# A change to a kernel

A Trainium2 kernel in raw Bass. Each change is traced through the code before it is run; then its result is given, and at the end why.

## The inputs

The reference program's inputs, by name, type and shape:

~~~text
L0_attn_x: float32 [2, 2048, 256]
L0_attn_W_attn: float32 [256, 768]
L0_attn_b_attn: float32 [768]
L0_attn_W_proj: float32 [256, 256]
L0_attn_b_proj: float32 [256]
L0_attn_omega: float32 [16, 128]
L0_ffn_Wg: float32 [4, 256]
L0_ffn_bg: float32 [4]
L0_ffn_Wi: float32 [1024, 256]
L0_ffn_Wo: float32 [256, 1024]
L0_ffn_A: float32 [4, 4, 256]
L0_ffn_B: float32 [4, 1024, 4]
L0_c: float32 [2, 256]
L0_wmod: float32 [256, 1536]
~~~

## The kernel

This version passes the check below. Parts that the changes do not touch are left out, as marked.

~~~python
from contextlib import ExitStack
import concourse.bass as bass
from concourse import mybir
P = 128
B, SEQ, C = 2, 2048, 256
H, DH, M = 16, 16, 128
F, E, R = 1024, 4, 4
T = 512
NT = T // P
KT = C // P
FT = F // P
NB = B * SEQ // T
BLOCKS_PER_ROW = SEQ // T
PAIRS = H // 2
GROUP = 4
GROUPS = H // GROUP
VA = P // GROUP
PAIR_ROWS = 2 * DH
XROWS = 3 * PAIR_ROWS + 4
LORA = E * R
LROWS = 96
LOGIT_ROW = 96
EPS_LN = 1e-5
EPS_DEN = 1e-6 * M
Q_SCALE = DH ** -0.5
TILES = 6
PAD = -3.0e38
AHEAD = {0: 1, 1: 1, 2: 2, 3: 1, 5: 1, 6: 1, 7: 1, 8: 1, 9: 2, 10: 1}
assert sum(AHEAD.values()) == 2 * TILES
QK_MOVES = (slice(0, 2), slice(2, 3), slice(3, 4))
ATTN_LOADS = 8
LATE_LOADS = 5 + E
ALU = mybir.AluOpType
ACT = mybir.ActivationFunctionType
AX = mybir.AxisListType
F32 = mybir.dt.float32
F32R = mybir.dt.float32r
CONSTS = {"ident": P, "causal": P, "headsum": VA, "prio": E}
class Signal:
    def __init__(self, sem, per):
        self.sem, self.per = sem, per
    def at(self, n, c):
        return n * self.per + c
def wait(eng, signal, n, c):
    eng.wait_ge(signal.sem, signal.at(n, c))
def build(nc, x, w_attn, b_attn, w_proj, b_proj, omega, wg, bg, wi, wo, lora_a, lora_b, cond, wmod,
          consts, norm_rows, out, parts_out, norms_out):
    ctx = ExitStack()
    with ctx:
        def sb(name, shape, dt=F32):
            return ctx.enter_context(nc.sbuf_tensor(name, shape, dt))
        def sig(name, per=0):
            return Signal(ctx.enter_context(nc.semaphore(name)), per)
# ... lines 54 to 87 left out
        xq = sb("xq", [XROWS, 2, PAIRS, T], F32R)
        v_ones = sb("v_ones", [P, NT, H, VA])
        phq = sb("phq", [P, 2, GROUP, T])
        phkT = sb("phkT", [P, 2, 2, T])
        am_phk = sb("am_phk", [P, 3, GROUP, T])
        am = am_phk[:, 0]
        prod_sb = sb("prod_sb", [P, NT, 2, P])
        s_sb = sb("s_sb", [P, NT, P])
        oT_sb = s_sb
        state = sb("state", [P, 2, GROUPS, P])
        den, rden = sb("den", [P, NT, GROUP]), sb("rden", [P, NT, GROUP])
        tg = sb("tg", [P, 2, 2 * C])
        low1, low2 = norm_r[0:LROWS], norm_l[0:LROWS]
# ... lines 101 to 121 left out
        gate_tmp = [am_phk[:, 1, 2 + q].rearrange("p (b c) -> p b c", b=B) for q in range(2)]
        wp = flat(s_sb[:]).rearrange("p (k c) -> p k c", k=KT)
        ga_rows = prod_sb[:, 1:3].rearrange("p b k m -> p b (k m)")
        lora_raw = prod_sb[:, 0, 0, :].rearrange("p (t e r) -> p t e r", t=FT, e=E)
        s_rep = tg[:].rearrange("p b n -> p (b n)")[:, 0:KT * B * P].rearrange("p (k b m) -> p k b m", k=KT, b=B)
        def bank(name):
            return ctx.enter_context(nc.psum_tensor(name, [P, 512], F32))
        ring = [bank(f"ring{i}") for i in range(4)]
        pa = [bank("pa0"), bank("pa1")]
        prod = ctx.enter_context(nc.psum_tensor("prod", [P, NT, 2, P], F32))
        pb = [prod[:, 2 * b:2 * b + 2].rearrange("p c k m -> p (c k m)") for b in range(2)]
        qk_bank = [pa[0], pa[1], ring[2], ring[3]]
        z_bank = [ring[3], ring[1], ring[0], ring[2]]
        score_bank = lambda q, a: (pa if q else pb)[a]
        proj_bank = lambda tile: pb[tile % 2] if tile < 2 * TILES else ring[tile % 4]
        ld_cond, ld_x, ld_const = sig("ld_cond"), sig("ld_x"), sig("ld_const")
        ld_mod = [sig("ld_mod0"), sig("ld_mod1")]
        ld_attn, ld_late, ld_low = sig("ld_attn"), sig("ld_late"), sig("ld_low")
        om_parts, om_moved = sig("om_parts"), sig("om_moved")
        set_const, set_silu, set_wa, set_mod = (sig("set_" + x) for x in ("const", "silu", "wa", "mod"))
        set_gate = [sig("set_ga"), sig("set_gb")]
        set_act, mods_ps, gates_ps, set_pool = sig("set_act"), sig("mods_ps"), sig("gates_ps"), sig("set_pool")
        wp_done = sig("wp_done")
        bias_gated = sig("bias_gated")
        late_pe, late_vec, late_act = sig("late_pe"), sig("late_vec"), sig("late_act")
        x_loaded, tok_free = sig("x_loaded", 16), sig("tok_free", 1)
        ln1_vec, ln1_pool, hn_ready = sig("ln1_vec", 10), sig("ln1_pool", 2), sig("hn_ready", 4)
        hT_ps, hT_r, hT_parts = sig("hT_ps", 2), sig("hT_r", 4), sig("hT_parts", 2)
        qk_ps, sq_ready = sig("qk_ps", 4), sig("sq_ready", 4)
        qk_split = sig("qk_split", 4)
        norm_mm, norm_full, norm_split = sig("norm_mm", 1), sig("norm_full", 1), sig("norm_split", 1)
        qk_out = [sig(name, 2 * 16) for name in ("q_out", "k0_out", "k1_out")]
        norm_out = sig("norm_out", 2 * 16)
        moved, moved_late = sig("moved", 10 * 16), sig("moved_late", 3 * 16)
        v_ps, v_done = sig("v_ps", 2), sig("v_done", 2)
        proj_ps, exp_done = sig("proj_ps", PAIRS * TILES), sig("exp_done", PAIRS * TILES)
        a_ps, am_done = sig("a_ps", H), sig("am_done", H)
        prod_ps, d_ps = sig("prod_ps", GROUPS), sig("d_ps", GROUPS)
        copied = [sig("copied0", GROUPS), sig("copied1", GROUPS)]
        s_step, read_ps = sig("s_step", (NT + 1) * GROUPS), sig("read_ps", GROUPS)
        oT_added, o_ps, y_step = sig("oT_added", GROUPS), sig("o_ps", GROUPS), sig("y_step", 3 * GROUPS)
        mod2_set, mod1_set, mod2c_set = sig("mod2_set", 1), sig("mod1_set", 1), sig("mod2c_set", 1)
        yT_ps, yT_done, prj_ps = sig("yT_ps", 2), sig("yT_done", 2), sig("prj_ps", 2)
        xr_loaded, xr_biased, x2_step = sig("xr_loaded", 16), sig("xr_biased", 1), sig("x2_step", 2)
        ln2_vec, ln2_pool = sig("ln2_vec", 10), sig("ln2_pool", 2)
        h2n_ready = [sig("h2n_vec", 2), sig("h2n_act", 2)]
        h2_ps = sig("h2_ps", 2)
        h2_full, h2_r, h2_parts = [sig("h2_full0", 1), sig("h2_full1", 1)], sig("h2_r", 2), sig("h2_parts", 2)
        lg_ps, lg_done, lt_ps = sig("lg_ps", 1), sig("lg_done", 1), sig("lt_ps", 1)
        low_high, low_split, low_masked = sig("low_high", 1), sig("low_split", 1), sig("low_masked", 2)
        rt, rt_exp, mask_ps = sig("rt", 24), sig("rt_exp", 1), sig("mask_ps", 2)
        rho_ps, rho_done = sig("rho_ps", 1), sig("rho_done", 1)
        z1_ps, r1_done, z2_ps = sig("z1_ps", FT), sig("r1_done", FT), sig("z2_ps", FT)
        r2_done, g_sum, g_high, g_low = (sig(name, FT) for name in ("r2_done", "g_sum", "g_high", "g_low"))
        wo_mm, fin = sig("wo_mm", FT), sig("fin", 2)
        scaled = sig("scaled", NT)
        out_done = sig("out_done", 32)
        x_rows = x.rearrange("b (n t p) c -> (b n) p t c", p=P, t=NT)
        out_rows = out.rearrange("b (n t p) c -> (b n) p t c", p=P, t=NT)
        def block_rows(rows, n):
            return rows[n] if isinstance(n, int) else rows[bass.ds(n, 1)].rearrange("o p t c -> p (o t) c")
        def over_tiles(row, k):
            return row.rearrange("p (o w) -> p o w", o=1).broadcast_to([P, k, row.shape[1]])
        def last_bc(ap, k):
            return ap.broadcast_to([ap.shape[0], ap.shape[1], k])
        block = ctx.enter_context(nc.Block())
        @block.sync
        def _(sp):
            def move(dst, src):
                return sp.dma_start(dst.bitcast(F32), src.bitcast(F32))
            def load(signal, *pairs):
                for dst, src in pairs:
                    sp.dma_start(dst, src, allow_slow_non_contiguous=True).then_inc(signal.sem, 16)
            row_bc = lambda ap, w: ap.rearrange("(o c) -> o c", o=1).broadcast_to([P, w])
            load(ld_cond, *((cT[:, k, :], cond[:, k * P:(k + 1) * P].rearrange("b p -> p b")) for k in range(KT)))
            load(ld_x, (tok[:], x_rows[0]))
            load(ld_const, (const[:], consts))
            for half, w in enumerate((slice(0, 2 * C), slice(2 * C, 6 * C))):
                load(ld_mod[half], *((wmod_raw[half][k], wmod[k * P:(k + 1) * P, w]) for k in range(KT)))
            load(ld_attn, (om_f, omega), (nrow_f, norm_rows),
# ... lines 202 to 227 left out
            def front_moves(n):
                def send(k):
                    tiles = QK_MOVES[k]
                    wait(sp, qk_split, n, tiles.stop)
                    for part, src in enumerate((qk_r, qk_l)):
                        sp.dma_start(parts_out[part, tiles].rearrange("j p t -> p j t"),
                                     src[:, tiles, :].bitcast(F32)).then_inc(qk_out[k].sem, 16)
                def fetch(k, signal):
                    wait(sp, qk_out[k], n, 32)
                    tiles = QK_MOVES[k]
                    kind, first = tiles.start // 2, tiles.start % 2 * (PAIRS // 2)
                    pairs = slice(first, first + (tiles.stop - tiles.start) * (PAIRS // 2))
                    for copy, part in enumerate((0, 0, 1)):
                        src = parts_out[part, tiles].rearrange("j (i r) t -> r (j i) t", r=PAIR_ROWS)
                        sp.dma_start(xq[copy * PAIR_ROWS:(copy + 1) * PAIR_ROWS, kind, pairs].bitcast(F32),
                                     src).then_inc(signal.sem, 16)
# ... lines 244 to 252 left out
                for part in range(2):
                    row = 3 * PAIR_ROWS + 2 * part
                    for a in range(2):
                        src = norms_out[part].rearrange("(j r) t -> r j t", r=VA)[a * GROUP:(a + 1) * GROUP]
                        sp.dma_start(xq[row + a:row + a + 1].rearrange("o k (f i) t -> o (k f) i t", f=2).bitcast(F32),
                                     src.rearrange("i j t -> j i t").rearrange("(o j) i t -> o j i t", o=1))\
                            .then_inc(moved.sem, 16)
                fetch(2, moved_late)
            def ffn_stores(n):
                dst = block_rows(out_rows, n)
                for b in range(2):
                    wait(sp, fin, n, b + 1)
                    sp.dma_start(dst[:, 2 * b:2 * b + 2, :],
                                 tg[:, b, :].rearrange("p (t c) -> p t c", t=2)).then_inc(out_done.sem, 16)
# ... lines 267 to 276 left out
        def _(pe):
            def split3(dst, w_r, w_l, v_r, v_l, first, last, shared=False):
                pe.matmul(dst, w_r, v_r, start=first, stop=False, skip_group_check=shared)
                pe.matmul(dst, w_l, v_r, start=False, stop=False, skip_group_check=shared)
                return pe.matmul(dst, w_r, v_l, start=False, stop=last, skip_group_check=shared)
# ... lines 282 to 294 left out
            def setup_gates():
                for which, dst in ((2, pb[0]), (5, pb[1])):
                    for b in range(B):
                        for k in range(KT):
                            mm = pe.matmul(dst[:, b * C:(b + 1) * C], s_rep[:, k, b, :],
                                           wmod_raw[1][k][:, (which - 2) * C:(which - 1) * C],
                                           start=k == 0, stop=k == KT - 1)
                    mm.then_inc(gates_ps.sem, 1)
            def transpose1(n):
                wait(pe, hn_ready, n, NT)
                for k in range(KT):
                    for t in range(NT):
                        mm = pe.transpose(ring[k][:, t * P:(t + 1) * P], tok[:, t, k * P:(k + 1) * P], ident)
                    mm.then_inc(hT_ps.sem, 1)
            def qk(n, j, ks=range(KT)):
                for k in ks:
                    if j == 0:
                        wait(pe, hT_parts, n, k + 1)
                    w = slice(j * P, (j + 1) * P)
                    mm = split3(qk_bank[j][:], wa_r[:, k, w], wa_l[:, k, w], h_r[:, k, :], h_l[:, k, :],
                                k == 0, k == KT - 1)
                if KT - 1 in ks:
                    mm.then_inc(qk_ps.sem, 1)
            def norms(n):
                wait(pe, sq_ready, n, 4)
                for j in range(4):
                    mm = pe.matmul(ring[0][j * VA:(j + 1) * VA, :], headsum, qk_sq[:, j, :], start=True, stop=True)
                mm.then_inc(norm_mm.sem, 1)
            def values(n):
                for t in range(NT):
                    dst = pb[t // 2][:, t % 2 * C:(t % 2 + 1) * C]
                    tt = slice(t * P, (t + 1) * P)
                    for k in range(KT):
                        mm = split3(dst, h_r[:, k, tt], h_l[:, k, tt],
                                    wa_r[:, k, 2 * C:3 * C], wa_l[:, k, 2 * C:3 * C], k == 0, k == KT - 1)
                    if t % 2:
                        mm.then_inc(v_ps.sem, 1)
# ... lines 332 to 363 left out
            def features(n, p, tiles=range(TILES)):
                for k in tiles:
                    tile = p * TILES + k
                    dst = proj_bank(tile)
                    if tile == 0:
                        wait(pe, moved, n, moved.per)
                    if tile == PAIRS // 2 * TILES:
                        wait(pe, moved_late, n, moved_late.per)
                    if 2 <= tile < 2 * TILES:
                        wait(pe, exp_done, n, tile - 1)
                    if tile >= 2 * TILES + 4:
                        wait(pe, exp_done, n, tile - 3)
                    if k < 4:
                        mm = pe.matmul(dst[:], omega_x[:, k // 2 * M:(k // 2 + 1) * M], xq[:, k % 2, p, :],
                                       start=True, stop=True)
                    else:
                        for c in range(2):
                            t = (2 * (k - 4) + c) * P
                            mm = pe.matmul(dst[:, c * 2 * M:(c + 1) * 2 * M], xq[:, 1, p, t:t + P], omega_x[:],
                                           start=True, stop=True)
                    mm.then_inc(proj_ps.sem, 1)
            def scores(n, q, a):
                if q:
                    wait(pe, exp_done, n, q * TILES + 2 * a + 2)
                if q == 0:
                    wait(pe, exp_done, n, 2 * TILES)
                if q == 1:
                    wait(pe, scaled, n, 2 * a + 2)
                if q > 1:
                    wait(pe, am_done, n, 2 * (q - 1) + a + 1)
                for c in range(NT):
                    tt = slice(c * P, (c + 1) * P)
                    mm = pe.matmul(score_bank(q, a)[:, tt], phkT[:, q % 2, a, tt],
                                   phq[:, q // 2 % 2, 2 * (q % 2) + a, tt], start=True, stop=True)
                mm.then_inc(a_ps.sem, 1)
            def products(n, gr):
                if gr == 0:
                    wait(pe, v_done, n, 2)
                else:
                    wait(pe, y_step, n, 3 * gr)
                wait(pe, am_done, n, GROUP * (gr + 1))
                wait(pe, exp_done, n, 2 * TILES * (gr + 1))
                for j in range(GROUP):
                    rows = slice(j * VA, (j + 1) * VA)
                    for c in range(NT):
                        both = am_phk[:, 0:2 + gr % 2:1 + gr % 2, j, c * P:(c + 1) * P]
                        mm = pe.matmul(prod[rows, c], v_ones[:, c, GROUP * gr + j, :], both, start=True, stop=True)
                mm.then_inc(prod_ps.sem, 1)
            def state_transpose(n, gr):
                for c in range(NT):
                    if c % 2 == 0:
                        wait(pe, copied[c // 2], n, gr + 1)
                    mm = pe.transpose(prod[:, c, 1, :], prod_sb[:, c, 1, :], ident)
                mm.then_inc(d_ps.sem, 1)
            def state_reads(n, gr):
                wait(pe, s_step, n, (NT + 1) * (gr + 1))
                for j in range(GROUP):
                    rows = slice(j * VA, (j + 1) * VA)
                    for c in range(NT):
                        mm = pe.matmul(prod[rows, c, 1, :], s_sb[:, c, rows], phq[:, gr % 2, j, c * P:(c + 1) * P],
                                       start=True, stop=True)
                mm.then_inc(read_ps.sem, 1)
            def out_transpose(n, gr):
                wait(pe, oT_added, n, gr + 1)
                for c in range(NT):
                    mm = pe.transpose(prod[:, c, 0, :], oT_sb[:, c, :], ident)
                mm.then_inc(o_ps.sem, 1)
            def attend(n, front_next):
                scores(n, 0, 0)
                scores(n, 0, 1)
                features(n, 2, range(4))
                scores(n, 1, 0)
                features(n, 2, range(4, TILES))
                scores(n, 1, 1)
                features(n, 3, range(4))
                for gr in range(GROUPS):
                    more = gr + 1 < GROUPS
                    q = 2 * gr + 2
                    products(n, gr)
                    if q + 1 < PAIRS:
                        features(n, q + 1, range(4, TILES))
                    if more:
                        scores(n, q, 0)
                    elif front_next:
                        qk(n + 1, 0, [0])
                        qk(n + 1, 1, [0])
                    state_transpose(n, gr)
                    if more:
                        scores(n, q, 1)
                        scores(n, q + 1, 0)
                    elif front_next:
                        qk(n + 1, 0, [1])
                        qk(n + 1, 1, [1])
                        qk(n + 1, 2, [0])
                    state_reads(n, gr)
                    if q + 2 < PAIRS:
# ... lines 460 to 472 left out
            def y_transpose(n):
                wait(pe, y_step, n, 3 * GROUPS)
                for k in range(KT):
                    for t in range(NT):
                        mm = pe.transpose(ring[k][:, t * P:(t + 1) * P], y[:, t, k * P:(k + 1) * P], ident)
                    mm.then_inc(yT_ps.sem, 1)
# ... lines 479 to 491 left out
            def base(n, f, ks=range(KT)):
                if f >= 4:
                    wait(pe, r2_done, n, f - 3)
                w = slice(f * P, (f + 1) * P)
                for k in ks:
                    if f == 0:
                        wait(pe, h2_parts, n, k + 1)
                    split3(z_bank[f % 4][:], wi_r[:, k, w], wi_l[:, k, w], h_r[:, k, :], h_l[:, k, :], k == 0, False)
            def ffn_head(n, front_next):
# ... lines 501 to 514 left out
                base(n, 0, [1])
                rows = slice(LOGIT_ROW, LOGIT_ROW + E)
                for t in range(NT):
                    mm = pe.transpose(pa[0][:, t * E:(t + 1) * E], lg[rows, t * P:(t + 1) * P], ident[rows, rows])
                mm.then_inc(lt_ps.sem, 1)
                base(n, 1)
# ... lines 521 to 525 left out
            def masks(n):
                for src, need, dst in ((mk1, 18, pa[1]), (mk2, 21, pa[0])):
                    wait(pe, rt, n, need)
                    for t in range(NT):
                        mm = pe.transpose(dst[0:LROWS, t * P:(t + 1) * P], src[:, t, :], ident)
                    mm.then_inc(mask_ps.sem, 1)
            def ratio(n):
                for t in range(NT):
                    mm = pe.transpose(pa[1][:, t * P:(t + 1) * P], r2[:, 0, t * P:(t + 1) * P], ident)
                mm.then_inc(rho_ps.sem, 1)
            def experts(n, front_next):
# ... lines 537 to 539 left out
                for f in range(FT + 3):
                    if f < FT:
                        if f == 0:
                            wait(pe, low_masked, n, 1)
                        w = slice(f * P, (f + 1) * P)
                        pe.matmul(z_bank[f % 4][:], lora_w[:, w], low1, start=False,
                                  stop=True).then_inc(z1_ps.sem, 1)
                    if f == 0:
                        wait(pe, rt, n, 22)
# ... lines 549 to 551 left out
                    if 1 <= f <= FT:
                        if f == 1:
                            wait(pe, low_masked, n, 2)
                        wait(pe, r1_done, n, f)
                        w = slice((f - 1) * P, f * P)
                        pe.matmul(z_bank[(f - 1) % 4][:], lora_w[:, w], low2, start=False, stop=True,
                                  skip_group_check=True).then_inc(z2_ps.sem, 1)
                    if front_next:
                        for _ in range(AHEAD.get(f, 0)):
                            features(n + 1, tile // TILES, [tile % TILES])
                            tile += 1
                    if f >= 3:
# ... lines 564 to 567 left out
                        for t in range(NT):
                            tt = slice(t * P, (t + 1) * P)
                            mm = split3(pa[t // 2][:, t % 2 * C:(t % 2 + 1) * C], g_r[:, k % 3, tt], g_l[:, k % 3, tt],
                                        wo_r[:, k, :], wo_l[:, k, :], k == 0 and t % 2 == 0, k == FT - 1, True)
                        mm.then_inc(wo_mm.sem, 1)
            pe.wait_ge(ld_const.sem, 16)
# ... lines 574 to 610 left out
            with pe.Fori(0, NB - 1) as i:
                attend(i, True)
                after_attend(i, True)
            attend(NB - 1, False)
            after_attend(NB - 1, False)
        @block.scalar
        def _(act):
            def setup():
                act.wait_ge(ld_cond.sem, 16 * KT)
                act.activation(sT[:], cT[:], ACT.Exp, scale=-1.0).then_inc(set_act.sem, 1)
                act.wait_ge(ld_attn.sem, 16 * ATTN_LOADS)
                act.activation(qk_bias[:], qk_bias[:], ACT.Copy, scale=Q_SCALE).then_inc(set_act.sem, 1)
            def front_hT(n):
                wait(act, mod1_set, n, 1)
                for k in range(KT):
                    wait(act, hT_ps, n, k + 1)
                    for dst in (h_f, h_r):
                        act.activation(dst[:, k, :], ring[k][:], ACT.Identity, bias=mod1_now[:, KT + k:KT + k + 1],
                                       scale=mod1_now[:, k:k + 1]).then_inc(hT_r.sem, 1)
            def front_qk(n, j):
                wait(act, qk_ps, n, j + 1)
                act.activation(qk_r[:, j, :], qk_bank[j][:], ACT.Identity,
                               bias=qk_bias[:, j:j + 1])
                act.activation(qk_sq[:, j, :], qk_bank[j][:], ACT.Square,
                               bias=qk_bias[:, j:j + 1]).then_inc(sq_ready.sem, 1)
            def front_norm(n):
                wait(act, norm_mm, n, 1)
                act.activation(norm_r[:], ring[0][:], ACT.Copy).then_inc(norm_full.sem, 1)
            def setup_late():
                for q in range(4):
                    act.wait_ge(late_pe.sem, q + 1)
                    w = slice(q % 2 * T, (q % 2 + 1) * T)
                    act.activation(wi_r[:, q // 2, w], ring[q][:], ACT.Copy).then_inc(late_act.sem, 1)
                for q in range(4):
                    act.wait_ge(late_pe.sem, 5 + q)
                    act.activation(wo_r[:, 2 * q:2 * q + 2, :].rearrange("p t c -> p (t c)"), (*pa, *pb)[q][:],
                                   ACT.Copy).then_inc(late_act.sem, 1)
                act.wait_ge(late_pe.sem, 9)
                act.activation(low_t[:].rearrange("p k m -> p (k m)"), ring[0][:, 0:KT * P],
                               ACT.Copy).then_inc(late_act.sem, 1)
                for half in range(2):
                    act.wait_ge(late_pe.sem, 10 + half)
                    act.activation(lora_w[:, half * T:(half + 1) * T], ring[1 + half][0:LROWS, :],
                                   ACT.Copy).then_inc(late_act.sem, 1)
            def features(n, q, tiles):
                for k in tiles:
                    tile = q * TILES + k
                    wait(act, proj_ps, n, tile + 1)
                    slot = q // 2 % 2
                    if k >= 4:
                        c = 2 * (k - 4) * P
                        dst = am_phk[:, 1 + slot, 2 * (q % 2):2 * (q % 2) + 2, c:c + 2 * P]\
                            .rearrange("p a (c m) -> p c a m", c=2)
                        src = proj_bank(tile)[:].rearrange("p (c a m) -> p c a m", c=2, a=2)
                    else:
                        dst = (phq[:, slot, 2 * (q % 2) + k // 2, :], phkT[:, q % 2, k // 2, :])[k % 2]
                        src = proj_bank(tile)[:]
                    act.activation(dst, src, ACT.Exp).then_inc(exp_done.sem, 1)
            def attend(n, front_next):
                features(n, 2, range(TILES))
                for gr in range(GROUPS):
                    ahead = 2 * gr + 3
                    if ahead < PAIRS:
                        features(n, ahead, range(4))
                    wait(act, prod_ps, n, gr + 1)
                    act.activation(prod_sb[:, 0:2].rearrange("p c k m -> p (c k m)"), pb[0],
                                   ACT.Copy).then_inc(copied[0].sem, 1)
                    if ahead < PAIRS:
                        features(n, ahead, range(4, TILES))
                    if ahead + 1 < PAIRS:
                        features(n, ahead + 1, range(TILES))
                    if front_next and gr == GROUPS - 2:
                        front_hT(n + 1)
            def y_copy(n):
                for k in range(KT):
                    wait(act, yT_ps, n, k + 1)
                    act.activation(yT[:, k, :], ring[k][:], ACT.Copy).then_inc(yT_done.sem, 1)
            def ffn(n, front_next):
                wait(act, ln2_pool, n, 2)
                for t in range(2, NT):
                    act.activation(tok[:, t, :], xr[:, t, :], ACT.Identity, bias=shift[:, t:t + 1],
                                   scale=rstd[:, t:t + 1]).then_inc(h2n_ready[1].sem, 1)
                wait(act, mod2c_set, n, 1)
                wait(act, h2_ps, n, 1)
                act.activation(h_f[:, 0, :], ring[3][:], ACT.Identity, bias=mod2_cols[:, KT:KT + 1],
                               scale=mod2_cols[:, 0:1]).then_inc(h2_full[0].sem, 1)
                for k in range(KT):
                    wait(act, h2_full[k], n, 1)
                    act.activation(h_r[:, k, :], h_f[:, k, :], ACT.Copy).then_inc(h2_r.sem, 1)
                wait(act, lg_ps, n, 1)
                act.activation(lg, ring[2][:], ACT.Copy).then_inc(lg_done.sem, 1)
                if front_next:
                    for signal in qk_out:
                        wait(act, signal, n + 1, 32)
                act.activation(low, ring[2][0:LROWS, :], ACT.Copy).then_inc(low_high.sem, 1)
                wait(act, rt, n, 10)
                act.activation(exo[:], ex[:], ACT.Exp).then_inc(rt_exp.sem, 1)
                tile = 0
                for f in range(FT + 3):
                    if f < FT:
                        wait(act, z1_ps, n, f + 1)
                        if f >= 4:
# ... lines 713 to 735 left out
            def after_attend(n, front_next):
                if front_next:
                    front_qk(n + 1, 0)
                    front_qk(n + 1, 1)
                y_copy(n)
                if front_next:
                    front_qk(n + 1, 2)
                    front_qk(n + 1, 3)
                    front_norm(n + 1)
                ffn(n, front_next)
            with act.Fori(0, NB - 1) as i:
                attend(i, True)
                after_attend(i, True)
            attend(NB - 1, False)
            after_attend(NB - 1, False)
        @block.vector
        def _(dve):
            def chain(signal):
                count = [0]
                def step(ins):
                    count[0] += 1
                    ins.then_inc(signal.sem, 1)
                    dve.wait_ge(signal.sem, count[0])
                return step
            def setup_constants():
                for tile, value in ((neg_half[:], -0.5), (state[:], 0.0),
                                    (v_ones[:, :, :, DH:VA], 1.0)):
                    dve.memset(tile, value).then_inc(set_const.sem, 1)
                dve.memset(omega_x[:].bitcast(F32), 0.0).then_inc(om_parts.sem, 1)
            def setup_silu():
                step = chain(set_silu)
                c_col, s_col = (ap[:].rearrange("p k b -> p (k b)") for ap in (cT, sT))
                dve.wait_ge(set_act.sem, 1)
                step(dve.tensor_scalar(ex[:, 0, 0:KT * B], s_col, 1.0, None, ALU.add))
                step(dve.reciprocal(exo[:, 0, 0:KT * B], ex[:, 0, 0:KT * B]))
                step(dve.tensor_tensor(s_col, c_col, exo[:, 0, 0:KT * B], ALU.mult))
                step(dve.tensor_copy(s_rep.rearrange("p k b m -> p (k b) m"),
                                     last_bc(sT[:].rearrange("p k (b o) -> p (k b) o", o=1), P)))
            mod_step = chain(set_mod)
            def setup_mods(step):
                dve.wait_ge(mods_ps.sem, step + 1)
                mods = pa[0][:, 0:8 * B].rearrange("p (m b) -> p b m", b=B)[:, :, 4 * step:4 * step + 4]
                dst = (mod1, mod2)[step][:, :, (0, 2 * C)[step]:]
                mod_step(dve.tensor_scalar(dst[:, :, 0:KT], mods[:, :, 0:KT], 1.0, None, ALU.add))
                mod_step(dve.tensor_copy(dst[:, :, KT:2 * KT], mods[:, :, KT:2 * KT]))
                if step == 0:
                    dve.tensor_copy(mod1_now[:], mod1[:, 0, :]).then_inc(mod1_set.sem, 1)
            def setup_attention():
                dve.wait_ge(ld_attn.sem, 16 * ATTN_LOADS)
                dve.tensor_copy(om_r[:], om_f).then_inc(om_parts.sem, 1)
                dve.tensor_copy(nrow_r[:], nrow_f).then_inc(om_parts.sem, 1)
                qk, v = slice(0, 2 * C), slice(2 * C, 3 * C)
                for k in range(KT):
                    dve.tensor_scalar(wa_r[:, k, qk], wa_raw[k][:, qk], Q_SCALE, None, ALU.mult).then_inc(set_wa.sem, 1)
# ... lines 790 to 799 left out
            def setup_gates():
                for q, dst in enumerate((ga_rows, mod2[:, :, 0:C])):
                    step = chain(set_gate[q])
                    raw = pb[q].rearrange("p (b c) -> p b c", b=B)
                    half_sign, twice_abs = gate_tmp
                    dve.wait_ge(gates_ps.sem, q + 1)
                    step(dve.tensor_scalar(half_sign, raw, 0.0, 0.5, ALU.is_ge, ALU.subtract))
                    step(dve.scalar_tensor_tensor(twice_abs, raw, 4.0, half_sign, ALU.mult, ALU.mult))
                    step(dve.scalar_tensor_tensor(dst, twice_abs, 0.5, half_sign, ALU.max, ALU.mult))
            def row_of(mod, n):
                row = n // BLOCKS_PER_ROW
                return mod[:, row, :] if isinstance(n, int) else \
                    mod[:, bass.ds(row, 1), :].rearrange("p o c -> p (o c)")
            def aggregate(n, vec):
                for t in range(NT):
                    dve.bn_aggr(mv[:, t, :], stats[:, t, :]).then_inc(vec.sem, 1)
                wait(dve, vec, n, 2 * NT)
                dve.tensor_scalar(var_eps[:], mv[:, :, 1], EPS_LN, None, ALU.add).then_inc(vec.sem, 1)
                dve.tensor_scalar(neg_mean[:], mv[:, :, 0], -1.0, None, ALU.mult).then_inc(vec.sem, 1)
            def normalize_apply(n, src, pool, ready):
                wait(dve, pool, n, 1)
                for t in range(NT if src is tok else 2):
                    dve.tensor_scalar(tok[:, t, :], src[:, t, :], mv[:, t, 0:1], rstd[:, t:t + 1],
                                      ALU.subtract, ALU.mult).then_inc(ready.sem, 1)
            def ln1_stats(n, first):
                if first:
                    dve.wait_ge(ld_x.sem, 16)
                else:
                    wait(dve, x_loaded, n - 1, 16)
                for t in range(NT):
                    dve.bn_stats(stats[:, t, :], tok[:, t, :]).then_inc(ln1_vec.sem, 1)
                wait(dve, ln1_vec, n, NT)
                if not first:
                    dve.tensor_copy(mod1_now[:], row_of(mod1, n)).then_inc(mod1_set.sem, 1)
                aggregate(n, ln1_vec)
            def h2_copy(n):
                wait(dve, h2_ps, n, 2)
                dve.tensor_scalar(h_f[:, 1, :], ring[1][:], mod2_cols[:, 1:2], mod2_cols[:, KT + 1:KT + 2],
                                  ALU.mult, ALU.add).then_inc(h2_full[1].sem, 1)
            def split_h(n, rounded, per, parts, ks=range(KT)):
                for k in ks:
                    wait(dve, rounded, n, per * (k + 1))
                    dve.tensor_tensor(h_l[:, k, :], h_f[:, k, :], h_r[:, k, :].bitcast(F32),
                                      ALU.subtract).then_inc(parts.sem, 1)
            def split_qk(n, j):
                wait(dve, sq_ready, n, j + 1)
                dve.scalar_tensor_tensor(qk_l[:, j, :], qk_bank[j][:], qk_bias[:, j:j + 1],
                                         qk_r[:, j, :].bitcast(F32), ALU.add, ALU.subtract).then_inc(qk_split.sem, 1)
            def split_norm(n):
                wait(dve, norm_full, n, 1)
                dve.tensor_tensor(norm_l[:], ring[0][:], norm_r[:].bitcast(F32),
                                  ALU.subtract).then_inc(norm_split.sem, 1)
            def values(n, halves=range(2)):
                for b in halves:
                    wait(dve, v_ps, n, b + 1)
                    dve.tensor_tensor(v_ones[:, 2 * b:2 * b + 2, :, 0:DH],
                                      pb[b].rearrange("p (t h d) -> p t h d", t=2, d=DH),
                                      over_tiles(v_bias[:], 2).rearrange("p t (h d) -> p t h d", d=DH),
                                      ALU.add).then_inc(v_done.sem, 1)
            def setup_late():
                for q in range(4):
                    dve.wait_ge(late_act.sem, q + 1)
                    w = slice(q % 2 * T, (q % 2 + 1) * T)
                    dve.tensor_tensor(wi_l[:, q // 2, w], ring[q][:], wi_r[:, q // 2, w].bitcast(F32),
                                      ALU.subtract).then_inc(late_vec.sem, 1)
                for q in range(4):
                    dve.wait_ge(late_act.sem, 5 + q)
                    two = slice(2 * q, 2 * q + 2)
                    dve.tensor_tensor(wo_l[:, two, :].rearrange("p t c -> p (t c)"), (*pa, *pb)[q][:],
                                      wo_r[:, two, :].rearrange("p t c -> p (t c)").bitcast(F32),
                                      ALU.subtract).then_inc(late_vec.sem, 1)
                for half in range(2):
                    dve.wait_ge(late_act.sem, 10 + half)
                    w = slice(half * T, (half + 1) * T)
                    dve.tensor_tensor(lora_w[32:64, w], ring[1 + half][32:64, :], lora_w[32:64, w].bitcast(F32),
                                      ALU.subtract).then_inc(late_vec.sem, 1)
            def gate_projection():
                dve.wait_ge(ld_late.sem, 16 * LATE_LOADS)
                for row in range(B):
                    dve.tensor_tensor(wp_ga[:, row], wp, over_tiles(ga_rows[:, row], KT),
                                      ALU.mult).then_inc(wp_done.sem, 1)
            def causal_scores(n, q, a):
                wait(dve, a_ps, n, 2 * q + a + 1)
                dve.tensor_tensor(am[:, 2 * (q % 2) + a, :].rearrange("p (c t) -> p c t", c=NT),
                                  score_bank(q, a)[:].rearrange("p (c t) -> p c t", c=NT),
                                  over_tiles(causal, NT), ALU.min).then_inc(am_done.sem, 1)
            def advance_state(n, gr):
                fresh = (n % BLOCKS_PER_ROW + BLOCKS_PER_ROW - 1) // BLOCKS_PER_ROW
                start = state[:, fresh, gr, :] if isinstance(n, int) else \
                    state[:, bass.ds(fresh, 1), gr, :].rearrange("p o m -> p (o m)")
                c0 = (NT + 1) * gr
                wait(dve, d_ps, n, gr + 1)
                dve.tensor_copy(s_sb[:, 0, :], start).then_inc(s_step.sem, 1)
                for c in range(NT):
                    wait(dve, s_step, n, c0 + c + 1)
                    after = s_sb[:, c + 1, :] if c + 1 < NT else state[:, 1, gr, :]
                    dve.tensor_tensor(after, s_sb[:, c, :], prod[:, c, 1, :], ALU.add).then_inc(s_step.sem, 1)
            def add_reads(n, gr):
                wait(dve, read_ps, n, gr + 1)
                dve.tensor_tensor(oT_sb[:], prod_sb[:, :, 0, :], prod[:, :, 1, :], ALU.add).then_inc(oT_added.sem, 1)
            def divide(n, gr):
                wait(dve, o_ps, n, gr + 1)
                if gr == 0:
                    wait(dve, out_done, n, out_done.per)
                o = prod[:, :, 0, :].rearrange("p c (j d) -> p c j d", j=GROUP)
                dve.tensor_scalar(den[:], o[:, :, :, DH], EPS_DEN, None, ALU.add).then_inc(y_step.sem, 1)
                wait(dve, y_step, n, 3 * gr + 1)
                dve.reciprocal(rden[:], den[:]).then_inc(y_step.sem, 1)
                wait(dve, y_step, n, 3 * gr + 2)
                dve.tensor_tensor(y[:, :, gr * GROUP * DH:(gr + 1) * GROUP * DH]
                                  .rearrange("p c (j d) -> p c j d", j=GROUP), o[:, :, :, 0:DH],
                                  rden[:].rearrange("p c (j o) -> p c j o", o=1).broadcast_to([P, NT, GROUP, DH]),
                                  ALU.mult).then_inc(y_step.sem, 1)
            def attend(n, front_next):
                for q in range(2):
                    for a in range(2):
                        causal_scores(n, q, a)
                for gr in range(GROUPS):
                    more = gr + 1 < GROUPS
                    q = 2 * gr + 2
                    wait(dve, prod_ps, n, gr + 1)
                    dve.tensor_copy(prod_sb[:, 2:4].rearrange("p c k m -> p (c k m)"), pb[1])\
                        .then_inc(copied[1].sem, 1)
                    if front_next and gr == GROUPS - 1:
                        split_h(n + 1, hT_r, 2, hT_parts, [1])
                    if more:
                        causal_scores(n, q, 0)
                    advance_state(n, gr)
                    if more:
                        causal_scores(n, q, 1)
                        causal_scores(n, q + 1, 0)
                    elif front_next:
                        split_qk(n + 1, 0)
                    add_reads(n, gr)
                    if gr == GROUPS - 2:
                        causal_scores(n, q + 1, 1)
                    divide(n, gr)
                    if gr < GROUPS - 2:
                        causal_scores(n, q + 1, 1)
                    if front_next and gr == 0:
                        ln1_stats(n + 1, False)
                    if front_next and gr == 1:
                        normalize_apply(n + 1, tok, ln1_pool, hn_ready)
                    if front_next and gr == 2:
                        split_h(n + 1, hT_r, 2, hT_parts, [0])
            def residual(n):
                wait(dve, xr_biased, n, 1)
                for b in range(2):
                    wait(dve, prj_ps, n, b + 1)
                    two = xr[:, 2 * b:2 * b + 2, :].rearrange("p t c -> p (t c)")
                    dve.tensor_tensor(two, pa[b][:], two, ALU.add).then_inc(x2_step.sem, 1)
                    wait(dve, x2_step, n, b + 1)
                    for t in (2 * b, 2 * b + 1):
                        dve.bn_stats(stats[:, t, :], xr[:, t, :]).then_inc(ln2_vec.sem, 1)
                wait(dve, ln2_vec, n, NT)
                dve.tensor_copy(mod2_cols[:], row_of(mod2, n)[:, 2 * C:]).then_inc(mod2c_set.sem, 1)
                aggregate(n, ln2_vec)
            def router(n):
                count = [0]
                def link(ins):
                    count[0] += 1
                    ins.then_inc(rt.sem, 1)
                def after(c=None):
                    wait(dve, rt, n, c or count[0])
# ... lines 964 to 970 left out
                def first_of_largest(values, largest, one):
                    link(dve.tensor_tensor(eq, values, col(largest), ALU.is_equal))
                    after()
                    link(dve.tensor_tensor(pr, eq, over_tiles(prio, NT), ALU.mult))
                    after()
                    link(dve.tensor_reduce(pm, pr, AX.X, ALU.max))
                    after()
                    link(dve.tensor_tensor(one, pr, col(pm), ALU.is_equal))
                    after()
# ... lines 980 to 1002 left out
            def mask_low(n, front_next):
                if front_next:
                    wait(dve, norm_out, n + 1, 32)
                wait(dve, low_split, n, 1)
                for q, (dst, src) in enumerate(((low1, pa[1][:]), (low2, pa[0][:]))):
                    wait(dve, mask_ps, n, q + 1)
                    dve.tensor_tensor(dst, low.bitcast(F32), src[0:LROWS],
                                      ALU.mult).then_inc(low_masked.sem, 1)
# ... lines 1011 to 1026 left out
            def finish(n):
                wait(dve, wo_mm, n, FT)
                for t in range(NT):
                    dve.scalar_tensor_tensor(tg[:, t // 2, t % 2 * C:(t % 2 + 1) * C],
                                             pa[t // 2][:, t % 2 * C:(t % 2 + 1) * C], w1[:, t:t + 1], gb_now,
                                             ALU.mult, ALU.mult).then_inc(scaled.sem, 1)
                for b in range(2):
                    wait(dve, scaled, n + 1, 2 * b + 2)
                    dve.tensor_tensor(tg[:, b, :], tg[:, b, :],
                                      xr[:, 2 * b:2 * b + 2, :].rearrange("p t c -> p (t c)"),
                                      ALU.add).then_inc(fin.sem, 1)
            def ffn_rest(n, front_next):
                wait(dve, lg_done, n, 1)
                wait(dve, low_high, n, 1)
                dve.tensor_tensor(low[64:96, :], lg[64:96], low[64:96, :].bitcast(F32),
                                  ALU.subtract).then_inc(low_split.sem, 1)
                router(n)
                mask_low(n, front_next)
                wait(dve, rt, n, 23)
                dve.reciprocal(w1[:], wsum[:]).then_inc(rt.sem, 1)
                experts(n)
                finish(n)
            setup_constants()
            ln1_stats(0, True)
            setup_silu()
            normalize_apply(0, tok, ln1_pool, hn_ready)
# ... lines 1053 to 1079 left out
            with dve.Fori(0, NB - 1) as i:
                attend(i, True)
                after_attend(i, True)
            attend(NB - 1, False)
            after_attend(NB - 1, False)
        @block.gpsimd
        def _(pool):
            def setup():
                pool.memset(low_raw, 0.0).then_inc(set_pool.sem, 1)
                pool.memset(mk1[:], 0.0).then_inc(set_pool.sem, 1)
                pool.memset(mk2[:], 0.0).then_inc(set_pool.sem, 1)
                pool.wait_ge(ld_late.sem, 16 * LATE_LOADS)
                pool.wait_ge(set_pool.sem, 3)
                for half, mk in enumerate((mk1, mk2)):
                    for q in range(3):
                        pool.tensor_copy(mk[:, :, 32 * q:32 * q + LORA],
                                         lora_raw[:, 4 * half:4 * half + 4].rearrange("p t e r -> p t (e r)"))\
                            .then_inc(set_pool.sem, 1)
            def gate_bias():
                pool.wait_ge(set_gate[0].sem, 3)
                pool.tensor_tensor(mod2[:, :, C:2 * C], ga_rows, over_tiles(bp_row, B), ALU.mult)\
                    .then_inc(bias_gated.sem, 1)
                pool.wait_ge(bias_gated.sem, 1)
                pool.wait_ge(set_gate[1].sem, 3)
                pool.wait_ge(set_mod.sem, 4)
            def rstd_of(n, vec, sem):
                wait(pool, vec, n, 2 * NT + 1)
                pool.tensor_tensor(rstd[:], var_eps[:], neg_half[:], ALU.pow).then_inc(sem.sem, 1)
                wait(pool, vec, n, 2 * NT + 2)
                wait(pool, sem, n, 1)
                pool.tensor_tensor(shift[:], neg_mean[:], rstd[:], ALU.mult).then_inc(sem.sem, 1)
            def attend(n, front_next):
                row = n // BLOCKS_PER_ROW
                src = mod2[:, row, 0:2 * C] if isinstance(n, int) else \
                    mod2[:, bass.ds(row, 1), 0:2 * C].rearrange("p o c -> p (o c)")
                pool.tensor_copy(mod2_now[:], src).then_inc(mod2_set.sem, 1)
                if front_next:
                    rstd_of(n + 1, ln1_vec, ln1_pool)
            def residual(n):
                wait(pool, xr_loaded, n, 16)
                wait(pool, mod2_set, n, 1)
                two = xr[:]
                pool.tensor_tensor(two, two, over_tiles(bpg_now, NT), ALU.add).then_inc(xr_biased.sem, 1)
# ... lines 1123 to 1126 left out
            with pool.Fori(0, NB - 1) as i:
                attend(i, True)
                residual(i)
                rstd_of(i, ln2_vec, ln2_pool)
# ... lines 1131 to 1134 left out
def constants():
# ... lines 1136 to 1138 left out
    causal = np.where(r[:, None] <= r[None, :], np.finfo(np.float32).max, 0).astype(np.float32)
    headsum = np.zeros((P, VA), np.float32)
    for p in range(P):
        h = p // DH
        headsum[p, h % 2 * GROUP + h // 2] = 1
    prio = np.broadcast_to(np.arange(E, 0, -1, dtype=np.float32), (P, E))
    consts = np.concatenate([ident, causal, headsum, prio], 1)
    rows = np.zeros((4, 2 * M), np.float32)
    for part in range(2):
        for a in range(2):
            rows[2 * part + a, a * M:(a + 1) * M] = -0.5
    return {"consts": np.ascontiguousarray(consts), "norm_rows": rows}
_INS = ['L0_attn_x', 'L0_attn_W_attn', 'L0_attn_b_attn', 'L0_attn_W_proj', 'L0_attn_b_proj', 'L0_attn_omega',
        'L0_ffn_Wg', 'L0_ffn_bg', 'L0_ffn_Wi', 'L0_ffn_Wo', 'L0_ffn_A', 'L0_ffn_B', 'L0_c', 'L0_wmod',
        'consts', 'norm_rows']
def kernel(**inputs):
# ... lines 1155 to 1160 left out
    for name in _INS:
        a = np.ascontiguousarray(inputs[name])
        arrays[f"in_{name}"] = a
        args.append(nc.dram_tensor(f"in_{name}", a.shape, mybir.dt.from_np(a.dtype), kind="ExternalInput").ap())
    out = nc.dram_tensor("out_x", (B, SEQ, C), F32, kind="ExternalOutput").ap()
    parts_out = nc.dram_tensor("qk_parts", (2, 4, P, T), F32, kind="Internal").ap()
    norms_out = nc.dram_tensor("norm_parts", (2, P, T), F32, kind="Internal").ap()
# ... lines 1168 to 1171 left out
~~~

## The check

Each version is built for the chip and then run in the instruction-level simulator with its race detector on. The run must end, and the outputs must be finite and agree with the reference within bounds. A version can fail by a data race, a semaphore race, a deadlock, NaN or inf, wrong values, a read of memory that it has not written, or a refusal by the build. The simulator fills memory that was never written with NaN and refuses most reads of bytes that still belong to an earlier tile.

## Change 1, to the kernel above

~~~diff
--- before.py
+++ after.py
@@ -156,7 +156,7 @@
         v_ps, v_done = sig("v_ps", 2), sig("v_done", 2)
         proj_ps, exp_done = sig("proj_ps", PAIRS * TILES), sig("exp_done", PAIRS * TILES)
         a_ps, am_done = sig("a_ps", H), sig("am_done", H)
-        prod_ps, d_ps = sig("prod_ps", GROUPS), sig("d_ps", GROUPS)
+        prod_ps, d_ps = sig("prod_ps", 2 * GROUPS), sig("d_ps", GROUPS)
         copied = [sig("copied0", GROUPS), sig("copied1", GROUPS)]
         s_step, read_ps = sig("s_step", (NT + 1) * GROUPS), sig("read_ps", GROUPS)
         oT_added, o_ps, y_step = sig("oT_added", GROUPS), sig("o_ps", GROUPS), sig("y_step", 3 * GROUPS)
@@ -403,12 +403,13 @@
                     wait(pe, y_step, n, 3 * gr)
                 wait(pe, am_done, n, GROUP * (gr + 1))
                 wait(pe, exp_done, n, 2 * TILES * (gr + 1))
-                for j in range(GROUP):
-                    rows = slice(j * VA, (j + 1) * VA)
-                    for c in range(NT):
+                for c in range(NT):
+                    for j in range(GROUP):
                         both = am_phk[:, 0:2 + gr % 2:1 + gr % 2, j, c * P:(c + 1) * P]
-                        mm = pe.matmul(prod[rows, c], v_ones[:, c, GROUP * gr + j, :], both, start=True, stop=True)
-                mm.then_inc(prod_ps.sem, 1)
+                        mm = pe.matmul(prod[j * VA:(j + 1) * VA, c], v_ones[:, c, GROUP * gr + j, :], both,
+                                       start=True, stop=True)
+                    if c % 2:
+                        mm.then_inc(prod_ps.sem, 1)
             def state_transpose(n, gr):
                 for c in range(NT):
                     if c % 2 == 0:
@@ -416,10 +417,10 @@
                     mm = pe.transpose(prod[:, c, 1, :], prod_sb[:, c, 1, :], ident)
                 mm.then_inc(d_ps.sem, 1)
             def state_reads(n, gr):
-                wait(pe, s_step, n, (NT + 1) * (gr + 1))
-                for j in range(GROUP):
-                    rows = slice(j * VA, (j + 1) * VA)
-                    for c in range(NT):
+                for c in range(NT):
+                    wait(pe, s_step, n, (NT + 1) * gr + c + 2)
+                    for j in range(GROUP):
+                        rows = slice(j * VA, (j + 1) * VA)
                         mm = pe.matmul(prod[rows, c, 1, :], s_sb[:, c, rows], phq[:, gr % 2, j, c * P:(c + 1) * P],
                                        start=True, stop=True)
                 mm.then_inc(read_ps.sem, 1)
@@ -672,7 +673,7 @@
                     ahead = 2 * gr + 3
                     if ahead < PAIRS:
                         features(n, ahead, range(4))
-                    wait(act, prod_ps, n, gr + 1)
+                    wait(act, prod_ps, n, 2 * gr + 1)
                     act.activation(prod_sb[:, 0:2].rearrange("p c k m -> p (c k m)"), pb[0],
                                    ACT.Copy).then_inc(copied[0].sem, 1)
                     if ahead < PAIRS:
@@ -917,7 +918,7 @@
                 for gr in range(GROUPS):
                     more = gr + 1 < GROUPS
                     q = 2 * gr + 2
-                    wait(dve, prod_ps, n, gr + 1)
+                    wait(dve, prod_ps, n, 2 * gr + 2)
                     dve.tensor_copy(prod_sb[:, 2:4].rearrange("p c k m -> p (c k m)"), pb[1])\
                         .then_inc(copied[1].sem, 1)
                     if front_next and gr == GROUPS - 1:
~~~

### Trace

1. The hunks in the diff's order.
 - Signals: `prod_ps` goes from `GROUPS` (4) to `2 * GROUPS` (8) increments per block.
 - `products`: the loops become chunk-outer, head-inner, with an increment after c=1 and after c=3. It writes `prod[rows, c]`, which is PSUM, and reads `v_ones` and `am_phk`.
 - `state_reads`: the loops become chunk-outer. The single wait for `(NT + 1) * (gr + 1)` on `s_step` becomes a wait per chunk for `(NT + 1) * gr + c + 2`. It reads `s_sb` and `phq` and writes `prod[rows, c, 1, :]`.
 - Scalar `attend`: the wait on `prod_ps` becomes `2 * gr + 1`.
 - Vector `attend`: the wait on `prod_ps` becomes `2 * gr + 2`.

2. Geometry of `prod`. The shape `[P, NT, 2, P]` in F32 is 4·2·128·4 = 4096 bytes per partition, so two 2 KiB banks. One chunk c takes 1024 bytes. Chunks 0 and 1 form the first bank (`pb[0]`) and chunks 2 and 3 the second (`pb[1]`). Inside a chunk, k=0 is the first 512 bytes and k=1 the second.

3. Counts of `prod_ps`. With per = 8, block n begins at 8n. Group 0 posts 8n+1 and 8n+2, group 1 posts 8n+3 and 8n+4, group 3 posts 8n+7 and 8n+8. ScalarE waits for 8n+1, 8n+3, 8n+5, 8n+7; VectorE for 8n+2, 8n+4, 8n+6, 8n+8. The four groups end exactly at 8(n+1), so the next block's base is right. All printed increments come from the PE queue. Part of the tensor queue's `attend` is left out, and no printed line there or elsewhere uses this signal besides those changed.

4. Does ScalarE copy a bank that is still being written? At 2·gr+1 the matmuls of c=0 and c=1 for all four j are issued, and the increment sits on c=1, j=3. The Trainium skill's tensor-engine page says that matmuls complete in program order, so both chunks of the first bank have landed. What PE still writes is c=2 and c=3, in the other bank. `copied[0]` reading `pb[0]` therefore shares no bank with it. VectorE reads `pb[1]` only after c=3. This closes.

5. Is the copy's target `prod_sb[:, 0:2]` free that early? Its readers of group gr-1 are `state_transpose` (on PE, earlier in program order) and `add_reads` on VectorE. `products` for gr ≥ 1 first executes `wait(pe, y_step, n, 3 * gr)`, and `divide` of group gr-1 waits for `o_ps`, which follows `oT_added`, which follows `add_reads`. The first `prod_ps` increment comes after that wait, so the copy does too. The new loop order leaves those waits where they were.

6. Does the interleaving of j inside one bank spoil the accumulation bits? Every matmul has `start=True, stop=True`, and j selects a separate 32-partition quadrant (VA = 32). No group accumulates over several matmuls, so a cleared bit costs nothing. The operands are the same slices as before.

7. `state_transpose` is unchanged: c=0 waits `copied[0]` and c=2 waits `copied[1]`, each by bank. The wait for `copied[0]` guards its writes to chunks 0 and 1, the wait for `copied[1]` those to chunks 2 and 3. Then `d_ps` is posted once per group, after c=3.

8. `advance_state` against the new `s_step` thresholds. Base c0 = 5·gr. The copy into `s_sb[:, 0]` posts c0+1. The loop at c waits for c0+c+1, reads `s_sb[:, c]` and `prod[:, c, 1, :]`, writes `s_sb[:, c + 1]` (or `state` at c=3) and posts c0+c+2. For gr=0 in block 0: copy → 1, c=0 → 2, c=1 → 3, c=2 → 4, c=3 → 5.

9. Are the bytes themselves safe in `state_reads`? At c=0 PE waits for 2: `s_sb[:, 0]` is written and `prod[:, 0, 1, :]` has been consumed. At c=3 it waits for 5, after the last add. Each PE write to `prod[rows, c, 1, :]` thus follows the read of those same bytes, and each `s_sb[:, c]` is complete. `oT_sb`, which aliases `s_sb`, is overwritten only after `read_ps`, posted after the whole loop. By address, nothing is wrong.

10. Are they safe by bank? At value c0+2 two waits are released at once: PE's wait for c=0 (c0+0+2) and VectorE's wait for its c=1 add (c0+1+1). PE then writes `prod[rows, 0, 1, :]`, j = 0..3, quadrants 0 to 3 of the first bank. VectorE reads `prod[:, 1, 1, :]` on all 128 partitions, also the first bank. VectorE posts c0+3 only when that read is done, and PE does not wait for c0+3 before c=0. Nothing orders the two.

11. The second bank repeats it. At c0+4 PE's c=2 writes `prod[rows, 2, 1, :]` while VectorE's c=3 add reads `prod[:, 3, 1, :]`. The c=1 step at c0+3 is harmless, because VectorE then has only chunks 2 and 3 left to read, in the second bank. The old single wait for c0+5 kept every PE write behind the last add.

12. Does other work on PE hide the window? In groups 0 to 2 `scores(n, q, 1)` and `scores(n, q + 1, 0)` come between `state_transpose` and `state_reads`. They depend on `am_done` from causal scores placed before `advance_state`, so they impose no order after the adds. At gr=3 of block NB-1 neither branch `more` nor `front_next` runs, and PE goes from `state_transpose` straight to `state_reads`. There it stands at the wait for c0+2 while VectorE performs the copy and the first add, and both engines are released by the same increment.

13. What such an overlap means: the Trainium skill's PSUM page says that two engines touching one bank and quadrant in the same cycle raise a collision, different columns included, and that accesses must be guarded by bank, not by address.

14. Weighing. The `prod_ps` split closes by bank and by count. No wait lacks an increment, so no hang is seen, and the operands are unchanged in kind. The per-chunk `s_step` wait lets PE write a bank that VectorE is reading, unordered in every group and released together in the last one. The forecast is a PSUM bank conflict reported as a data race between the matmuls of `state_reads` and the adds of `advance_state`.

Verdict before the run: it fails with a data race (chance of passing: 6 in 100).

### Result

The version failed with a data race.

~~~text
PsumBankConflict: PSUM bank conflict (core 0): PE WRITE(prod) and the earlier DVE READ(prod) both use PSUM bank 6, partitions 0-31, and nothing orders them: the earlier instruction is DVE instruction #74 and engine PE is only synchronized with DVE instructions through #73.
Prior Instruction I-2705 : DVE TensorTensor wait:S[s_step]>=R[DVE_tmp_2702] out=[dt.float32@s_sb_set+256:[[512, 128], [1, 128]]] in=[dt.float32@s_sb_set+128:[[512, 128], [1, 128]], dt.float32@prod_set+384:[[1024, 128], [1, 128]]] op=AluOpType.add  update:S[s_step]++1
Current Instruction I-532 :  PE Matmult wait:S[s_step]>=R[PE_tmp_529] out=[dt.float32@prod_set+128:[[1024, 32], [1, 128]]] in=[dt.float32@phq_set:[[4096, 128], [1, 128]], dt.float32@s_sb_set:[[512, 128], [1, 32]]] start_tensor_calc=True stop_tensor_calc=True tile_size=(128, 32) tile_position=(0, 0) 
~~~

## Trying a fix

Step 10 found it: the earlier DVE #74 is the c=1 add, reading `prod_set+384` (chunk 1), while PE writes `prod_set+128` (chunk 0), both bank 6; PE is synchronized only through #73. A repair needs waits per bank in `state_reads`, which also mends step 11's repeat.

~~~diff
--- before.py
+++ after.py
@@ -419,5 +419,6 @@
             def state_reads(n, gr):
                 for c in range(NT):
-                    wait(pe, s_step, n, (NT + 1) * gr + c + 2)
+                    if c % 2 == 0:
+                        wait(pe, s_step, n, (NT + 1) * gr + c + 3)
                     for j in range(GROUP):
                         rows = slice(j * VA, (j + 1) * VA)
~~~

At c=0 PE now waits for 5·gr+3, after the adds of chunks 0 and 1; at c=2 for 5·gr+5, after the last add. While PE writes the first bank, VectorE can read only the second. Chunks 1 and 3 need no further wait, since their `s_sb` slices are already complete. Both counts are reached before VectorE waits on `read_ps`, so no deadlock follows. The `prod_ps` split stays; the residual risk is a fault in a left-out line. Chance of passing: 94 in 100.

The patched version passed the check.

The run confirms that the waits for 5·gr+3 and 5·gr+5 order the writes of `state_reads` after the adds on each bank; the patched version was not run on a chip. The patch cures both banks without excess order. It gives up the wait per chunk: the overlap left is PE on the first bank with the adds on the second. The `prod_ps` split passed along with it, though no run tested that split alone.

## Why change 1 failed

The deciding rule, that PSUM is guarded by bank and quadrant and not by address, comes from the message and the Trainium skill's PSUM page. Before the change, the one wait for all five `s_step` counts of a group protected these lines. A chip would be harmed where the accesses overlap: the skill page gives a collision error and wrong read data. No chip run is shown.

The trace in hindsight. The forecast of the failure was right. Steps 10 and 11 hold, and step 10 decided it. Recounted: a chunk is 1024 bytes, the `s_step` counts for gr=0 of block 0 run from 1 to 5, and the `prod_ps` base is 8n. The second-bank pair of step 11 is not in the message and was not run as a separate failure; in the patched version the wait for c0+5 covers it. The patched version keeps the `prod_ps` split, so steps 3 to 6 stand under this check. Step 3 noted left-out lines in the tensor queue's `attend`; the verdict did not rest on them.

To carry over. When one wait before a PSUM loop is split into a wait per chunk, check for each new threshold which reads and writes by other engines in the same bank and quadrant are still pending, not only the accesses to the bytes being written.
